# A change to a kernel

A Trainium2 kernel in raw Bass. Each change is traced through the code before it is run; then its result is given, and at the end why.

## The inputs

The reference program's inputs, by name, type and shape:

~~~text
L0_attn_x: float32 [16, 512, 256]
L0_attn_Wq: float32 [256, 256]
L0_attn_bq: float32 [256]
L0_attn_Wk: float32 [256, 256]
L0_attn_bk: float32 [256]
L0_attn_Wv: float32 [256, 256]
L0_attn_bv: float32 [256]
L0_attn_Wo: float32 [256, 256]
L0_attn_bo: float32 [256]
L0_attn_gamma: float32 [256]
L0_attn_beta: float32 [256]
L0_attn_W1: float32 [256, 1024]
L0_attn_b1: float32 [1024]
L0_attn_W2: float32 [1024, 256]
L0_attn_b2: float32 [256]
L0_ffn_scores: float32 [1024, 8]
L0_ffn_expert_weights: float32 [1024, 2]
L0_ffn_expert_indices: int32 [1024, 2]
L0_ffn_w1: float32 [8, 256, 1024]
L0_ffn_w2: float32 [8, 1024, 256]
L0_ffn_bias: float32 [256]
L0_c: float32 [16, 256]
L0_wmod: float32 [256, 1536]
L1_attn_wq: float32 [256, 256]
L1_attn_wk: float32 [256, 256]
L1_attn_wv: float32 [256, 256]
L1_attn_wo: float32 [256, 256]
L1_attn_bo: float32 [256]
L1_ffn_qw: float32 [256, 256]
L1_ffn_qb: float32 [256]
L1_ffn_kw: float32 [256, 64]
L1_ffn_kb: float32 [64]
L1_ffn_vw: float32 [256, 64]
L1_ffn_vb: float32 [64]
L1_ffn_ow: float32 [256, 256]
L1_ffn_ob: float32 [256]
L1_ffn_gate_w: float32 [256, 8]
L1_ffn_w1: float32 [8, 256, 512]
L1_ffn_w2: float32 [8, 512, 256]
L1_ffn_norm1_w: float32 [256]
L1_ffn_norm2_w: float32 [256]
L1_c: float32 [16, 256]
L1_wmod: float32 [256, 1536]
~~~

## The kernel

This version passes the check below. Parts that the changes do not touch are left out, as marked.

~~~python
from contextlib import ExitStack
import concourse.bass as bass
from concourse import mybir
F32 = mybir.dt.float32
BF16 = mybir.dt.bfloat16
I32 = mybir.dt.int32
U32 = mybir.dt.uint32
ACT = mybir.ActivationFunctionType
ALU = mybir.AluOpType
AX = mybir.AxisListType
P = 128
D = 256
C = D // P
B = 16
S = 512
NT = S // P
T = B * S
PAD = 64
# ... lines 19 to 21 left out
H0, DH0 = 8, 32
SCALE0 = float(DH0) ** -0.5
F0 = 1024
NF0 = F0 // P
# ... lines 26 to 30 left out
HQ, HKV, DHQ = 16, 4, 16
# ... lines 32 to 49 left out
        self.eng, self.sem, self.base, self.per, self.n = eng, sem, base, per, 0
# ... lines 51 to 53 left out
    def settle(self):
        self.eng.wait_ge(self.sem, self.base + self.n)
    def close(self):
        assert self.n == self.per, (self.n, self.per)
def bank(m, i):
    return m.psum[:, i, :]
def tile_maker(nc, ctx):
    def sb(name, shape, dtype=F32):
        return ctx.enter_context(nc.sbuf_tensor(name, shape, dtype))
    return sb
def allocate(nc, ctx):
# ... lines 65 to 67 left out
    sb = tile_maker(nc, ctx)
    m.waits_taken = ctx.enter_context(nc.semaphore("waits_taken"))
    m.x_first = ctx.enter_context(nc.semaphore("x_first"))
    m.x_second = ctx.enter_context(nc.semaphore("x_second"))
# ... lines 72 to 77 stand in the diff
    m.x = sb("x", [P, T // P * D])
    m.ident = sb("ident", [P, P])
# ... lines 80 to 83 left out
    m.gate_rows = sb("gate_rows", [P, 4, D])
# ... lines 85 to 87 left out
    m.meanvar = sb("meanvar", [P, 2 * NT, 2])
    m.var_eps = sb("var_eps", [P, 2 * NT])
    m.newton = sb("newton", [P, 2 * NT])
    m.rstd = sb("rstd", [P, 2 * NT])
    m.xn = sb("xn", [P, NT, D])
    return m
def mixer_weights(nc, m, ctx):
    sb = tile_maker(nc, ctx)
# ... lines 96 to 107 left out
def take_wait(eng, m):
    eng.sem_inc(m.waits_taken, 1)
def emit_rsqrt(dve, step, m, out, var, eps, n, last=None):
# ... lines 111 to 116 left out
        step(dve.scalar_tensor_tensor(out=h, in0=out, scalar=-0.5, in1=out, op0=ALU.mult, op1=ALU.mult))
# ... lines 118 to 126 left out
def emit_layernorm(dve, step, m, tiles, ready, tile_wait=None, free_wait=None, out=None):
    for t in range(NT):
        if tile_wait:
            tile_wait(t)
        step(dve.bn_stats(m.bn[:, t, :], tiles[t]))
    step.settle()
    take_wait(dve, m)
    for t in range(NT):
        step(dve.bn_aggr(m.meanvar[:, t, :], m.bn[:, t, :]))
    step.settle()
    emit_rsqrt(dve, step, m, m.rstd[:, 0:NT], m.meanvar[:, 0:NT, 1], LN_EPS, NT)
    if free_wait:
        free_wait()
    for t in range(NT):
        dve.tensor_scalar((out or m.xn)[:, t, :], tiles[t], m.meanvar[:, t, 0:1], m.rstd[:, t:t + 1],
                          ALU.subtract, ALU.mult).then_inc(ready, 1)
LN_STEPS = 2 * NT + 11
def emit_rms_scale(dve, step, m, tiles, eps, tile_wait=None):
# ... lines 145 to 166 left out
def setup_block(nc, m, I, mods_dram):
    ctx = ExitStack()
    with nc.cleanup_on_exit(), ctx:
        def sb(name, shape, dtype=F32):
            return ctx.enter_context(nc.sbuf_tensor(name, shape, dtype))
        def sem(name):
            return nc.alloc_semaphore(name=name)
        cond = sb("cond", [B, 2, D])
        wmod = sb("wmod", [P, 2, C, 6 * D])
        expc = sb("expc", [B, 2, D])
        silu = sb("silu", [B, 2, D])
# ... lines 178 to 185 stand in the diff
        constants = sem("constants")
        exp_done = sem("exp_done")
# ... lines 188 to 193 left out
        rows_ready = sem("rows_ready")
# ... lines 195 to 197 left out
        block = ctx.enter_context(nc.Block())
        @block.sync
# ... lines 200 to 206 stand in the diff
            for b in range(B):
                sp.dma_start(xs[:, b, :, :], xv[b])\
                    .then_inc(m.x_first if b < 2 else m.x_second if b < 4 else m.x_rest, 16)
# ... lines 210 to 217 stand in the diff
        def _(pool):
            pool.memset(m.ident[:, :], 0.0).then_inc(zeroed, 1)
            pool.memset(m.ident_bf[:, :], 0.0).then_inc(zeroed, 1)
            pool.memset(m.band_mask[:, :, :, :], 0.0).then_inc(zeroed, 1)
            pool.memset(m.ones_col[:, :], 1.0).then_inc(constants, 1)
            pool.wait_ge(zeroed, 3)
# ... lines 224 to 227 left out
            pool.affine_select(out=w, in_=w, compare_op=ALU.is_ge, fill=NEG, base=0, pattern=[[0, 6], [1, D]],
                               channel_multiplier=-1).then_inc(zeroed, 1)
            pool.wait_ge(zeroed, 4)
            pool.affine_select(out=w, in_=w, compare_op=ALU.is_ge, fill=NEG, base=2 * PAD, pattern=[[0, 6], [-1, D]],
                               channel_multiplier=1).then_inc(zeroed, 1)
            pool.wait_ge(zeroed, 5)
# ... lines 234 to 236 left out
            pool.affine_select(out=m.band_mask[:, 2, :, :], in_=m.band_mask[:, 2, :, :], compare_op=ALU.is_ge,
                               fill=NEG, base=PAD + P - 1, pattern=[[0, 2], [-1, D]], channel_multiplier=0)\
                .then_inc(constants, 1)
        @block.scalar
        def _(act):
# ... lines 242 to 248 stand in the diff
            step = Steps(dve, step_s, 0, 0)
            dve.wait_ge(exp_done, 1)
# ... lines 251 to 260 left out
            for layer in (0, 1):
                dve.wait_ge(mod_done, NBLK * (layer + 1))
# ... lines 263 to 274 left out
                step(dve.tensor_scalar(gates, gates, 0.25, None, ALU.max))
                step.settle()
# ... lines 277 to 282 stand in the diff
                        .then_inc(rows_ready, 1)
                else:
                    dve.tensor_tensor(rows[:, 1, 1, :], rows[:, 1, 0, :], bias_rows[:, 2, :], ALU.mult)\
                        .then_inc(rows_ready, 1)
                    dve.memset(rows[:, 1, 3, :], 0.0).then_inc(rows_ready, 1)
                    dve.tensor_copy(rows[:, 1, 4, :], mod[:, 1, 4, :]).then_inc(rows_ready, 1)
                    dve.tensor_tensor(rows[:, 1, 5, :], mod[:, 1, 3, :], bias_rows[:, 3, :], ALU.add)\
                        .then_inc(rows_ready, 1)
            for layer in (0, 1):
                dve.wait_ge(cols_done, layer + 1)
                dve.tensor_copy((m.mod_cols0, m.mod_cols1)[layer][:, :, :, :].rearrange("p s c b -> p (s c b)"),
                                bank(m, 6 + layer)[:, 0:4 * C * B]).then_inc(mod_ready, 1)
        @block.tensor
        def _(pe):
# ... lines 297 to 304 left out
            for layer in (0, 1):
                pe.wait_ge(wmod_in[layer], 16)
                for n in range(NBLK):
                    for c in range(C):
                        mm = pe.matmul(bank(m, NBLK * layer + n)[0:B, :], condT[:, layer, c, :],
# ... lines 310 to 316 stand in the diff
                        mm = pe.transpose(bank(m, 6 + layer)[:, j:j + B], mod[:, layer, slot, c * P:(c + 1) * P],
                                          m.ident[0:B, 0:B])
                mm.then_inc(cols_done, 1)
def local_weights(nc, m, ctx):
    sb = tile_maker(nc, ctx)
    m.wq0, m.wk0, m.wv0, m.wo0 = (sb(n, [P, C, D]) for n in ("wq0", "wk0", "wv0", "wo0"))
# ... lines 323 to 329 stand in the diff
def load_local_weights(sp, m, I):
    for tile, k in ((m.wq0, "Wq"), (m.wk0, "Wk"), (m.wv0, "Wv"), (m.wo0, "Wo")):
        sp.dma_start(tile[:, :, :], I[f"L0_attn_{k}"].rearrange("(c p) n -> p c n", p=P)).then_inc(m.local_w_in, 16)
    for tile, k in ((m.bq0, "bq"), (m.bk0, "bk"), (m.gamma0, "gamma"), (m.beta0, "beta"), (m.b1_0, "b1")):
# ... lines 334 to 346 stand in the diff
def local_attention_block(nc, m, I, mods_dram, padded_dram):
    ctx = ExitStack()
    with nc.cleanup_on_exit(), ctx:
        def sem(name):
            return nc.alloc_semaphore(name=name)
        sb = tile_maker(nc, ctx)
        hT = sb("hT", [P, 2, C, PAD + S])
        qT = sb("qT", [P, 2, C, S])
# ... lines 355 to 371 stand in the diff
        zero_filled = sem("a_zero_filled")
        zeroed = sem("a_zeroed")
        bq_ready = sem("a_bq_ready")
        rows_in = sem("a_rows_in")
        norm2_s = sem("a_second_norm_steps")
        stats_s = sem("a_resid_stats")
# ... lines 378 to 388 left out
        p_ready = sem("a_probs_ready")
        pT_done = sem("a_probsT_done")
        pT_act = sem("a_probsT_act")
# ... lines 392 to 397 stand in the diff
        rn_ready = sem("a_resid_norm_ready")
        x2_done = sem("a_x2T_done")
# ... lines 400 to 402 left out
        gelu_ready = sem("a_gelu_ready")
# ... lines 404 to 448 stand in the diff
                act.activation(hT[:, par, 0, PAD:PAD + S], bank(m, at), ACT.Identity,
                               bias=m.mod_cols0[:, 0, 0, bass.ds(b, 1)], scale=m.mod_cols0[:, 1, 0, bass.ds(b, 1)])
                act.activation(hT[:, par, 0, 0:PAD], bank(m, at)[:, S - PAD:S], ACT.Identity,
                               bias=m.mod_cols0[:, 0, 0, bass.ds(b, 1)], scale=m.mod_cols0[:, 1, 0, bass.ds(b, 1)])\
                    .then_inc(hT_act, 1)
            def queries(b, par, at):
                for c in range(C):
                    act.wait_ge(q_done, b * C + c + 1)
# ... lines 457 to 467 stand in the diff
                    act.wait_ge(pT_done, b * (4 * NT) + 4 * t + j + 1)
                    act.activation(probsT[:, j:8:4, :, :],
                                   bank(m, j).rearrange("p (i k q) -> p i k q", i=2, k=2), ACT.Copy).then_inc(pT_act, 1)
            def mlp_input(b, at):
                act.wait_ge(x2_done, b * C + 1)
                act.activation(x2T[:, 0, :], bank(m, at), ACT.Identity, bias=m.beta0[:, 0:1],
                               scale=m.gamma0[:, 0:1]).then_inc(x2_act, 1)
            def gelus(b, first, at):
                for f in range(first, first + 4):
                    act.wait_ge(up_done, b * NF0 + f + 1)
                    act.activation(actT[:, f, :], bank(m, spare(at + f - first)), ACT.Gelu, bias=m.b1_0[:, f:f + 1])\
                        .then_inc(gelu_ready, 1)
            def body(b, par, prev=True, cur=True, nxt=True):
                if cur:
                    exps(b, 0)
                    copy_probsT(b, 0)
                if nxt:
                    modulate(b + 1, 1 - par, spare(2))
                    queries(b + 1, 1 - par, (spare(4), spare(5)))
                if cur:
                    exps(b, 1)
                if prev:
                    mlp_input(b - 1, spare(7))
                if cur:
                    copy_probsT(b, 1)
                if prev:
                    gelus(b - 1, 0, 10)
                if cur:
                    exps(b, 2)
                    copy_probsT(b, 2)
                if prev:
                    gelus(b - 1, 4, 17)
                if cur:
                    exps(b, 3)
                    copy_probsT(b, 3)
# ... lines 503 to 510 left out
            body(B - 1, 1, nxt=False)
            body(B, 0, cur=False, nxt=False)
# ... lines 513 to 519 stand in the diff
                dve.tensor_scalar(hT[:, par, 1, PAD:PAD + S], bank(m, at), m.mod_cols0[:, 1, 1, bass.ds(b, 1)],
                                  m.mod_cols0[:, 0, 1, bass.ds(b, 1)], ALU.mult, ALU.add)
                dve.tensor_scalar(hT[:, par, 1, 0:PAD], bank(m, at)[:, S - PAD:S],
# ... lines 523 to 541 left out
            def copy_probsT(b, t):
                for j in (1, 3):
# ... lines 544 to 561 stand in the diff
                for t in range(NT):
                    step(dve.bn_aggr(m.meanvar[:, t, :], bn2[:, t, :]))
# ... lines 564 to 570 stand in the diff
                dve.wait_ge(x2_done, b * C + C)
                dve.tensor_scalar(x2T[:, 1, :], bank(m, at), m.gamma0[:, 1:2], m.beta0[:, 1:2], ALU.mult, ALU.add)\
# ... lines 573 to 579 stand in the diff
                dve.wait_ge(y_done, b * NT + t + 1)
                dve.tensor_tensor(scaled[:, t, :], bank(m, at)[:, 0:D], m.gate_rows[:, 0, :], ALU.mult)\
                    .then_inc(scaled_ready, 1)
            def body(b, par, first=False, second=False, third=False, cur=True, nxt=True, norm=True):
                prev = not first
                prev2 = prev and not second
                if cur:
                    row_max(b, 0)
                if prev:
                    normalise(b - 1, 3)
                if prev2:
# ... lines 591 to 602 stand in the diff
                if prev2:
                    gate(b - 2, 3, spare(6), not third)
                if prev:
# ... lines 606 to 612 stand in the diff
                if nxt:
# ... lines 614 to 620 stand in the diff
                    row_max(b, 3)
                    normalise(b, 2)
                if nxt:
                    values(b + 1, 1 - par, (spare(21), spare(22)))
                if prev:
# ... lines 626 to 632 stand in the diff
            dve.wait_ge(m.x_first, 32)
# ... lines 634 to 647 left out
            body(B, 0, cur=False, nxt=False, norm=False)
            gate(B - 1, 2, 5)
            gate(B - 1, 3, 7)
# ... lines 651 to 657 stand in the diff
                    mm = pe.transpose(bank(m, at)[:, t * P:(t + 1) * P], m.xn[:, t, c * P:(c + 1) * P], m.ident[:, :])
# ... lines 659 to 671 left out
            def scores(b, t, par, first=False):
# ... lines 673 to 679 left out
                for j in range(4):
                    pe.matmul(bank(m, j), m.ident_bf[:, :],
                              m.band_mask[:, variant, :, :].rearrange("p r k -> p (r k)"), start=True, stop=False,
                              skip_group_check=True)
                for i in range(2):
                    for j in range(4):
                        mm = pe.matmul(bank(m, j)[:, i * 2 * P:(i + 1) * 2 * P],
                                       qT[32 * j:32 * j + DH0, par, i, t * P:(t + 1) * P],
                                       kT[32 * j:32 * j + DH0, par, i, t * P:(t + 2) * P], start=False, stop=True,
                                       skip_group_check=True)
                mm.then_inc(s_done, 1)
            def transpose_probs(b, t):
                for j in range(4):
                    pe.wait_ge(p_ready, b * (4 * NT) + 4 * t + j + 1)
# ... lines 694 to 698 left out
            def weigh_values(b, t, par, first=False):
                if t == 0:
                    pe.wait_ge(v_ready, b * 2 + 2)
                if not first:
                    pe.wait_ge(o_ready, b * NT + t)
                pe.wait_ge(pT_act, b * (2 * NT) + 2 * t + 2)
                pe.wait_ge(pT_dve, b * (2 * NT) + 2 * t + 2)
                for c in range(C):
                    for k in range(2):
                        for j in range(4):
                            h = 4 * c + j
# ... lines 710 to 734 stand in the diff
                    mm = pe.matmul(bank(m, at), m.w1_0[:, c, f * P:(f + 1) * P], x2T[:, c, :],
                                   start=(c == 0), stop=(c == C - 1))
# ... lines 737 to 747 stand in the diff
            def gated(b, t):
                pe.wait_ge(scaled_ready, b * NT + t + 1)
            def resid_of(b, t):
                pe.wait_ge(r_ready, b * NT + t + 1)
            def body(b, par, first=False, second=False, cur=True, nxt=True):
                prev = not first
                prev2 = prev and not second
# ... lines 755 to 763 left out
                if prev:
                    if prev2:
# ... lines 766 to 772 stand in the diff
                    transpose_hidden(b + 1, 0, spare(2))
                    if prev2:
# ... lines 775 to 794 left out
                if prev:
                    for c in range(C):
                        if nxt:
                            pe.wait_ge(q_ready, (b + 1) * C + c + 1)
                        elif c == 0:
# ... lines 800 to 811 stand in the diff
                    up(0, spare(10))
                    up(1, spare(11))
# ... lines 814 to 823 left out
                if nxt:
# ... lines 825 to 833 left out
                    project_inputs(m.wk0, 1, 1 - par, spare(15), k_done)
                if cur:
# ... lines 836 to 842 stand in the diff
                            pe.wait_ge(k_ready, (b + 1) * C + j + 1)
# ... lines 844 to 867 left out
                if prev:
                    gelu_of(b - 1, 7)
                    down(0, spare(23))
                if cur:
# ... lines 872 to 878 stand in the diff
                    down(1, spare(25))
# ... lines 880 to 904 left out
def routed_experts_block(nc, m, I, mods_dram):
# ... lines 906 to 908 left out
    ctx = ExitStack()
    with ctx:
        def sem(name):
            return ctx.enter_context(nc.semaphore(name))
        sb = tile_maker(nc, ctx)
# ... lines 914 to 916 left out
        actT = sb("actT_e", [P, 2, NF0, S])
# ... lines 918 to 927 left out
        rows_in = sem("b_rows_in")
# ... lines 929 to 940 left out
        bias_added = sem("b_bias_added")
# ... lines 942 to 944 left out
        def load_rows(sp, b):
            sp.dma_start(m.gate_rows[:, :, :], mods_dram[0, bass.ds(b, 1), 0:4, :].rearrange("a s d -> (a s) d")
                         .partition_broadcast(P)).then_inc(rows_in, 16)
# ... lines 948 to 982 left out
        def _(pool):
            pool.iota(expert_i[:, :], [[1, E]], base=0, channel_multiplier=0).then_inc(iota_ready, 1)
            pool.wait_ge(xn_ready, NG * NT)
            with pool.Fori(0, B) as b:
                pool.wait_ge(rows_in, b * 16 + 16)
                take_wait(pool, m)
                xb = m.x[:, bass.ds(b * (NT * D), NT * D)].rearrange("p (t d) -> p t d", t=NT)
# ... lines 990 to 1087 left out
def wait_from(eng, sem, value):
    if not (isinstance(value, int) and value <= 0):
        eng.wait_ge(sem, value)
def mixer_block(nc, m, I, mods_dram, stack_dram, padded_dram, src_dram):
    ctx = ExitStack()
    with ctx:
        def sem(name):
            return ctx.enter_context(nc.semaphore("c_" + name))
        sb = tile_maker(nc, ctx)
# ... lines 1097 to 1101 left out
        before = sb("before", [P, P], BF16)
# ... lines 1103 to 1105 left out
        xn = m.xn
        hT = sb("hT1", [P, C, S])
# ... lines 1108 to 1117 left out
        scaled = sb("scaled1", [P, NT, D])
# ... lines 1119 to 1125 left out
        negmax = sb("negmax1", [P, NT, HQ])
# ... lines 1127 to 1132 left out
        resid = sb("resid1", [P, NT, D])
        src = sb("src", [P, NT, D])
        bn1, bn2, bnr = (sb(n, [P, NT, 6]) for n in ("bn_x", "bn_x2", "bn_r"))
# ... lines 1136 to 1160 left out
        rows_in = sem("rows_in")
# ... lines 1162 to 1203 left out
        bias_added = sem("bias_added")
        scaled_ready = sem("scaled_ready")
# ... lines 1206 to 1236 left out
        r_ready = sem("resid_ready")
# ... lines 1238 to 1255 left out
        def x_tile(b, t):
            return m.x[:, bass.ds(b * (NT * D) + t * D, D)]
# ... lines 1258 to 1268 left out
            def load_rows(b):
                wait_from(sp, scaled_ready, b * 2)
                take_wait(sp, m)
                wait_from(sp, bias_added, b * NT)
                take_wait(sp, m)
                sp.dma_start(m.gate_rows[:, 0:2, :], mods_dram[1, bass.ds(b, 1), 0:2, :]
                             .rearrange("a s d -> (a s) d").partition_broadcast(P)).then_inc(rows_in, 16)
# ... lines 1276 to 1320 left out
            def body(b, par, part):
                if part(2):
                    load_rows(b + 2)
                if part(0):
                    max_rows(b, 2)
                if part(0):
                    load_h2_rows(b)
                if part(1):
                    store_keys(b + 1)
                if part(1):
                    store_first(b + 1)
                if part(1):
                    load_stack(b + 1, 0)
                if part(1):
                    load_stack(b + 1, 1)
                if part(0):
                    max_rows(b, 3)
                if part(1):
                    max_rows(b + 1, 0)
                if part(1):
                    store_second(b + 1)
                if part(1):
                    load_stack(b + 1, 2)
                if part(-1):
                    store_src(b - 1)
                if part(1):
                    load_stack(b + 1, 3)
                if part(1):
                    max_rows(b + 1, 1)
# ... lines 1350 to 1396 left out
            def add_branch(b, j):
                pool.wait_ge(scaled_ready, b * 2 + j + 1)
                pool.wait_ge(bias_added, b * NT + NT)
                take_wait(pool, m)
                for t in (2 * j, 2 * j + 1):
                    pool.tensor_tensor(x_tile(b, t), x_tile(b, t), scaled[:, t, :], ALU.add).then_inc(x_ready, 1)
# ... lines 1403 to 1427 left out
            def hidden_rows(b, par):
                step = Steps(pool, h2row_s, b * (3 * NT), 3 * NT)
                wait_from(pool, src_ready, b * NT)
                pool.wait_ge(h2rows_in, b * 16 + 16)
                pool.wait_ge(xn2_ready, b * NT + NT)
                take_wait(pool, m)
                for t in range(NT):
                    step(pool.tensor_tensor(resid[:, t, :], x_tile(b, t), mv2[:, par, t, 0:1].to_broadcast([P, D]),
                                            ALU.subtract))
                step.settle()
                take_wait(pool, m)
                for t in range(NT):
                    step(pool.tensor_tensor(resid[:, t, :], resid[:, t, :],
                                            rstd2[:, par, t:t + 1].to_broadcast([P, D]), ALU.mult))
                step.settle()
                take_wait(pool, m)
                for t in range(NT):
                    step(pool.tensor_tensor(resid[:, t, :], resid[:, t, :], m.gate_rows[:, 2, :], ALU.mult))
                step.settle()
                take_wait(pool, m)
                for t in range(NT):
                    pool.tensor_tensor(resid[:, t, :], resid[:, t, :], m.gate_rows[:, 3, :], ALU.add)\
                        .then_inc(h2row_ready, 1)
                step.close()
# ... lines 1452 to 1749 left out
            def second_norm(b, par, j):
                if j == 0:
                    dve.wait_ge(rstd2_ready, b + 1)
                    wait_from(dve, hT_done, (b + 2) * C if not isinstance(b, int) else min(b + 2, B) * C)
                    take_wait(dve, m)
                for t in (2 * j, 2 * j + 1):
                    dve.tensor_scalar(xn[:, t, :], x_tile(b, t), mv2[:, par, t, 0:1], rstd2[:, par, t:t + 1],
                                      ALU.subtract, ALU.mult).then_inc(xn2_ready, 1)
# ... lines 1758 to 1834 left out
            def residual(b, j):
                if j == 0:
                    dve.wait_ge(h2row_ready, b * NT + NT)
                    take_wait(dve, m)
                dve.wait_ge(r_done, b * 2 + j + 1)
                dve.tensor_tensor(resid[:, 2 * j:2 * j + 2, :], halves(bank(m, RB)), resid[:, 2 * j:2 * j + 2, :],
                                  ALU.add).then_inc(r_ready, 1)
# ... lines 1842 to 2341 left out
def experts_block(nc, m, I, padded_dram, expert_out):
    U = 2 * CT
    ctx = ExitStack()
    with ctx:
        def sem(name):
            return ctx.enter_context(nc.semaphore("d_" + name))
        sb = tile_maker(nc, ctx)
# ... lines 2349 to 2352 left out
        actT = sb("actT_x", [P, NF1, S])
# ... lines 2354 to 2373 left out
            def load_rows(i, u):
                sp.dma_start(xe[:, u % 2, :, :], padded_dram[bass.ds((i * U + u) * S, S), :]
                             .rearrange("(t p) d -> p t d", p=P)).then_inc(x_in[u % 2], 16)
# ... lines 2377 to 2438 left out
                def transpose(u):
                    pe.wait_ge(x_in[u % 2], i * (16 * CT) + 16 * (u // 2) + 16)
                    for t in range(NT):
                        for c in range(C):
                            mm = pe.transpose(bank(m, c)[:, t * P:(t + 1) * P], xe[:, u % 2, t, c * P:(c + 1) * P],
                                              m.ident[:, :])
                    mm.then_inc(xT_done, 1)
# ... lines 2446 to 2474 left out
def combine_block(nc, m, I, mods_dram, src_dram, expert_out, out):
    ctx = ExitStack()
    with ctx:
        def sem(name):
            return ctx.enter_context(nc.semaphore("e_" + name))
        sb = tile_maker(nc, ctx)
# ... lines 2481 to 2485 left out
        got = sb("got", [P, 2, NT, TOPK, D])
# ... lines 2487 to 2499 left out
        CHUNK = NT * D
        @block.sync
        def _(sp):
            sp.dma_start(n2w[:, :], I["L1_ffn_norm2_w"].partition_broadcast(P)).then_inc(n2w_in, 16)
            with sp.Fori(0, B // 2) as i:
                for u in range(2):
# ... lines 2506 to 2508 left out
                    sp.dma_start(gate2[:, u, :], mods_dram[1, bass.ds(2 * i + u, 1), 2:3, :]
                                 .rearrange("a s d -> (a s d)").partition_broadcast(P)).then_inc(src_in[u], 16)
# ... lines 2511 to 2536 left out
        def _(dve):
            dve.sem_inc(used, 2)
            dve.wait_ge(n2w_in, 16)
            with dve.Fori(0, B // 2) as i:
# ... lines 2541 to 2562 left out
                for u in range(2):
# ... lines 2564 to 2568 left out
                    xb = m.x[:, bass.ds((2 * i + u) * CHUNK, CHUNK)]
                    dve.tensor_tensor(xb, xb, z[:, u, :, :].rearrange("p t d -> p (t d)"), ALU.add)\
# ... lines 2571 to 2577 stand in the diff
    expert_out = nc.dram_tensor("expert_out", (E * CAP, D), F32, kind="Internal").ap()
    src_dram = nc.dram_tensor("src_rows", (T, D), F32, kind="Internal").ap()
    ctx = ExitStack()
# ... lines 2581 to 2609 left out
~~~

## The check

Each version is built for the chip and then run in the instruction-level simulator with its race detector on. The run must end, and the outputs must be finite and agree with the reference within bounds. A version can fail by a data race, a semaphore race, a deadlock, NaN or inf, wrong values, a read of memory that it has not written, or a refusal by the build. The simulator fills memory that was never written with NaN and refuses most reads of bytes that still belong to an earlier tile. The race detector takes semaphore waits and drains, with what follows from them, as order. Queue order serves between TensorE's matmuls and transposes, except in the row-tile case below; on another engine it does not order a compute instruction's write after an earlier compute instruction's read, whatever the distance. It also counts as data races, when nothing orders them, two engines on one PSUM bank and 32-partition quadrant, reads included; two matmuls from different row tiles of one tiling mode into one bank and quadrant; and two Pool instructions in which different Q7 cores both read or both write the same 16 partitions, the cores being counted from each operand's start partition. A wait on an engine's compute instruction covers its earlier compute instructions. Most reads of SBUF or PSUM bytes last written under another tensor's name are refused, padding included.

## Change 1, to the kernel above

~~~diff
--- before.py
+++ after.py
@@ -72,6 +72,7 @@
     m.local_w_in = ctx.enter_context(nc.semaphore("local_w_in"))
     m.norm0_s = ctx.enter_context(nc.semaphore("first_norm_steps"))
     m.xn0_ready = ctx.enter_context(nc.semaphore("first_norm_ready"))
+    m.xn0_read = ctx.enter_context(nc.semaphore("first_norm_read"))
     m.x_rest = ctx.enter_context(nc.semaphore("x_rest"))
     m.mixer_w_in = ctx.enter_context(nc.semaphore("mixer_w_in"))
     m.psum = ctx.enter_context(nc.psum_tensor("psum", [P, 8, 512], F32))
@@ -178,8 +179,8 @@
         condT = sb("condT", [P, 2, C, B])
         mod = sb("mod", [B, 2, 6, D])
         sign = sb("sign", [B, 2, 2, D])
-        rows = sb("rows", [B, 2, 6, D])
-        bias_rows = sb("bias_rows", [B, 4, D])
+        rows = sb("rows", [B, 2, 7, D])
+        bias_rows = sb("bias_rows", [B, 7, D])
         cond_in = sem("cond_in")
         wmod_in = [sem("wmod_in0"), sem("wmod_in1")]
         zeroed = sem("zeroed")
@@ -200,7 +201,8 @@
         def _(sp):
             for layer in (0, 1):
                 sp.dma_start(cond[:, layer, :], I[f"L{layer}_c"]).then_inc(cond_in, 16)
-            for i, n in enumerate(("L0_attn_b2", "L0_ffn_bias", "L1_attn_bo", "L1_ffn_ob")):
+            for i, n in enumerate(("L0_attn_b2", "L0_ffn_bias", "L1_attn_bo", "L1_ffn_ob",
+                                   "L0_attn_beta", "L0_attn_bo", "L0_attn_gamma")):
                 sp.dma_start(bias_rows[:, i, :], I[n].partition_broadcast(B)).then_inc(cond_in, 16)
             xv = I["L0_attn_x"].rearrange("b (t p) d -> b p t d", p=P)
             xs = m.x[:, :].rearrange("p (b t d) -> p b t d", b=B, d=D)
@@ -210,8 +212,8 @@
                 if b == 1:
                     load_local_weights(sp, m, I)
             for layer in (0, 1):
-                n = (4, 6)[layer]
-                sp.wait_ge(rows_ready, (2, 6)[layer])
+                n = (7, 6)[layer]
+                sp.wait_ge(rows_ready, (5, 9)[layer])
                 sp.dma_start(mods_dram[layer, :, 0:n, :], rows[:, layer, 0:n, :]).then_inc(rows_out, 16)
             sp.wait_ge(rows_out, 32)
         @block.gpsimd
@@ -242,7 +244,7 @@
             for layer in (0, 1):
                 act.dma_start(wmod[:, layer, :, :], I[f"L{layer}_wmod"].rearrange("(c p) n -> p c n", p=P))\
                     .then_inc(wmod_in[layer], 16)
-            act.wait_ge(cond_in, 16 * 6)
+            act.wait_ge(cond_in, 16 * 9)
             act.activation(expc[:, :, :], cond[:, :, :], ACT.Exp, scale=-1.0).then_inc(exp_done, 1)
         @block.vector
         def _(dve):
@@ -277,6 +279,13 @@
                 step(dve.tensor_tensor(rows[:, layer, 0:3:2, :], gates, sign[:, layer, :, :], ALU.mult))
                 step.settle()
                 if layer == 0:
+                    step(dve.tensor_tensor(bias_rows[:, 0, :], bias_rows[:, 0, :], bias_rows[:, 4, :], ALU.add))
+                    dve.tensor_copy(rows[:, 0, 4, :], mod[:, 0, 1, :]).then_inc(rows_ready, 1)
+                    dve.tensor_tensor(rows[:, 0, 5, :], mod[:, 0, 0, :], bias_rows[:, 5, :], ALU.add)\
+                        .then_inc(rows_ready, 1)
+                    dve.tensor_tensor(rows[:, 0, 6, :], rows[:, 0, 0, :], bias_rows[:, 6, :], ALU.mult)\
+                        .then_inc(rows_ready, 1)
+                    step.settle()
                     dve.tensor_tensor(rows[:, 0, 1, :], rows[:, 0, 0, :], bias_rows[:, 0, :], ALU.mult)\
                         .then_inc(rows_ready, 1)
                     dve.tensor_tensor(rows[:, 0, 3, :], rows[:, 0, 2, :], bias_rows[:, 1, :], ALU.mult)\
@@ -310,7 +319,7 @@
                                        wmod[:, layer, c, 512 * n:512 * (n + 1)], start=(c == 0), stop=(c == C - 1))
                     mm.then_inc(mod_done, 1)
             for layer in (0, 1):
-                pe.wait_ge(rows_ready, (2, 6)[layer])
+                pe.wait_ge(rows_ready, (5, 9)[layer])
                 for i, slot in enumerate((0, 1, 3, 4)):
                     for c in range(C):
                         j = (i * C + c) * B
@@ -323,7 +332,6 @@
     m.bq0, m.bk0, m.gamma0, m.beta0 = (sb(n, [P, C]) for n in ("bq0", "bk0", "gamma0", "beta0"))
     m.b1_0 = sb("b1_0", [P, NF0])
     m.bv0_rows = sb("bv0_rows", [P, D])
-    m.bo0_rows = sb("bo0_rows", [P, D])
     m.w1_0 = sb("w1_0", [P, C, F0])
     m.band_mask = sb("band_mask", [P, 3, 2, D], BF16)
     m.w2_0 = sb("w2_0", [P, NF0, D])
@@ -334,13 +342,16 @@
         sp.dma_start(tile[:, :], I[f"L0_attn_{k}"].rearrange("(c p) -> p c", p=P),
                      allow_slow_non_contiguous=True).then_inc(m.local_w_in, 16)
     sp.dma_start(m.bv0_rows[:, :], I["L0_attn_bv"].partition_broadcast(P)).then_inc(m.local_w_in, 16)
-    sp.dma_start(m.bo0_rows[:, :], I["L0_attn_bo"].partition_broadcast(P)).then_inc(m.local_w_in, 16)
     sp.dma_start(m.w1_0[:, :, :], I["L0_attn_W1"].rearrange("(c p) f -> p c f", p=P)).then_inc(m.local_w_in, 16)
     sp.dma_start(m.w2_0[:, :, :], I["L0_attn_W2"].rearrange("(f p) d -> p f d", p=P)).then_inc(m.local_w_in, 16)
-LOCAL_LOADS = 13
+LOCAL_LOADS = 12
 def first_norm0(dve, m, b):
     step = Steps(dve, m.norm0_s, b * LN_STEPS, LN_STEPS)
-    emit_layernorm(dve, step, m, [m.x[:, bass.ds(b * (NT * D) + t * D, D)] for t in range(NT)], m.xn0_ready)
+    def rows_read():
+        wait_from(dve, m.xn0_read, b * NT)
+        take_wait(dve, m)
+    emit_layernorm(dve, step, m, [m.x[:, bass.ds(b * (NT * D) + t * D, D)] for t in range(NT)], m.xn0_ready,
+                   None, rows_read)
     step.close()
 def spare(j):
     return 5 + j % 3
@@ -355,17 +366,19 @@
         kT = sb("kT", [P, 2, C, SP_])
         v = sb("v", [P, 2, NT, D])
         bq_scaled = sb("bq_scaled", [P, C])
-        ones = sb("ones", [P, DH0])
         negmax = sb("negmax", [P, H0])
         probs = sb("probs", [P, H0, 2 * P])
         probsT = sb("probsT", [P, H0, 2, P])
-        rz = sb("rz", [P, D])
+        zsum = sb("zsum", [P, 2, H0])
+        rz = sb("rz", [P, 2, H0])
+        z_wide = sb("z_wide", [P, D])
+        gate_gamma = sb("gate_gamma", [P, D])
         attnT = sb("attnT", [P, C, P])
-        resid = sb("resid", [P, NT, D])
+        resid = sb("resid", [P, 2, NT, D])
         x2T = sb("x2T", [P, C, S])
         actT = sb("actT", [P, NF0, S])
         scaled = sb("scaled", [P, NT, D])
-        ZR = 4
+        ZR = 1
         zeros = sb("zeros", [P, ZR * D])
         bn2 = m.bn[:, NT:2 * NT, :]
         zeros_ready = sem("a_zeros_ready")
@@ -392,6 +405,7 @@
         pT_dve = sem("a_probsT_dve")
         o_done = sem("a_attn_done")
         rz_ready = sem("a_row_recip")
+        z_ready = sem("a_row_recip_wide")
         o_ready = sem("a_attn_ready")
         r_done = sem("a_resid_done")
         r_ready = sem("a_resid_ready")
@@ -404,45 +418,106 @@
         y_done = sem("a_y_done")
         scaled_ready = sem("a_scaled_ready")
         x_added = sem("a_x_added")
-        bias_added = sem("a_bias_added")
+        norm_rows_in = sem("a_norm_rows_in")
+        hidden_s = sem("a_hidden_scaled")
+        hidden_ready = sem("a_hidden_rows_ready")
+        rn_scaled = sem("a_resid_norm_scaled")
+        rn_shifted = sem("a_resid_norm_shifted")
+        rn_added = sem("a_resid_norm_added")
         block = ctx.enter_context(nc.Block())
-        def load_rows(sp, b):
-            sp.dma_start(m.gate_rows[:, 0:2, :], mods_dram[0, bass.ds(b, 1), 0:2, :].rearrange("a s d -> (a s) d")
-                         .partition_broadcast(P)).then_inc(rows_in, 16)
         @block.sync
         def _(sp):
-            load_rows(sp, 0)
+            def load_norm_rows(b):
+                wait_from(sp, hidden_ready, b * NT)
+                take_wait(sp, m)
+                sp.dma_start(m.gate_rows[:, 2:4, :], mods_dram[0, bass.ds(b, 1), 4:6, :].rearrange("a s d -> (a s) d")
+                             .partition_broadcast(P)).then_inc(norm_rows_in, 16)
+            def load_gate_rows(b):
+                wait_from(sp, scaled_ready, b * NT)
+                take_wait(sp, m)
+                wait_from(sp, rn_added, b * NT)
+                take_wait(sp, m)
+                sp.dma_start(m.gate_rows[:, 0:2, :], mods_dram[0, bass.ds(b, 1), 0:2, :].rearrange("a s d -> (a s) d")
+                             .partition_broadcast(P)).then_inc(rows_in, 16)
+                sp.dma_start(gate_gamma[:, :], mods_dram[0, bass.ds(b, 1), 6, :].rearrange("a d -> (a d)")
+                             .partition_broadcast(P)).then_inc(rows_in, 16)
+            load_norm_rows(0)
+            load_gate_rows(0)
+            load_norm_rows(1)
             sp.wait_ge(zeros_ready, 1)
             for r in range(0, E * CAP, P * ZR):
                 sp.dma_start(padded_dram[r:r + P * ZR, :].rearrange("(p r) d -> p (r d)", p=P), zeros[:, :])\
                     .then_inc(zero_filled, 16)
-            with sp.Fori(1, B) as b:
-                sp.wait_ge(scaled_ready, b * NT)
-                sp.wait_ge(bias_added, b)
-                load_rows(sp, b)
+            with sp.Fori(1, B - 1) as b:
+                load_gate_rows(b)
+                load_norm_rows(b + 1)
+            load_gate_rows(B - 1)
             sp.wait_ge(zero_filled, 16 * (E * CAP // (P * ZR)))
         @block.gpsimd
         def _(pool):
             pool.memset(zeros[:, :], 0.0).then_inc(zeros_ready, 1)
-            pool.memset(ones[:, :], 1.0).then_inc(zeroed, 1)
             pool.memset(kT[:, :, :, :], 0.0).then_inc(zeroed, 1)
-            with pool.Fori(0, B) as b:
+            def hidden_rows(b, par):
+                pool.wait_ge(norm_rows_in, b * 16 + 16)
                 pool.wait_ge(m.xn0_ready, b * NT + NT)
-                pool.wait_ge(rows_in, b * 16 + 16)
+                wait_from(pool, rn_added, (b - 1) * NT)
                 take_wait(pool, m)
-                xb = m.x[:, bass.ds(b * (NT * D), NT * D)].rearrange("p (t d) -> p t d", t=NT)
-                pool.tensor_tensor(xb, xb, m.gate_rows[:, 1:2, :].to_broadcast([P, NT, D]), ALU.add)\
-                    .then_inc(bias_added, 1)
-                pool.wait_ge(bias_added, b + 1)
-                for t in range(NT):
-                    pool.wait_ge(scaled_ready, b * NT + t + 1)
-                    take_wait(pool, m)
-                    x_tile = m.x[:, bass.ds(b * (NT * D) + t * D, D)]
-                    pool.tensor_tensor(x_tile, x_tile, scaled[:, t, :], ALU.add).then_inc(x_added, 1)
+                for t in range(NT):
+                    pool.tensor_tensor(resid[:, par, t, :], m.xn[:, t, :], m.gate_rows[:, 2, :], ALU.mult)\
+                        .then_inc(m.xn0_read, 1)
+                pool.wait_ge(m.xn0_read, b * NT + NT)
+                take_wait(pool, m)
+                for t in range(NT):
+                    pool.tensor_tensor(resid[:, par, t, :], resid[:, par, t, :], m.gate_rows[:, 3, :], ALU.add)\
+                        .then_inc(hidden_ready, 1)
+            def x_tile(b, t):
+                return m.x[:, bass.ds(b * (NT * D) + t * D, D)]
+            def add_norm(b, par):
+                pool.wait_ge(rows_in, b * 32 + 32)
+                pool.wait_ge(x2_done, b * C + C)
+                take_wait(pool, m)
+                for t in range(NT):
+                    pool.tensor_tensor(resid[:, par, t, :], resid[:, par, t, :], gate_gamma[:, :], ALU.mult)\
+                        .then_inc(rn_scaled, 1)
+                pool.wait_ge(rn_scaled, b * NT + NT)
+                take_wait(pool, m)
+                for t in range(NT):
+                    pool.tensor_tensor(resid[:, par, t, :], resid[:, par, t, :], m.gate_rows[:, 1, :], ALU.add)\
+                        .then_inc(rn_shifted, 1)
+                pool.wait_ge(rn_shifted, b * NT + NT)
+                take_wait(pool, m)
+                for t in range(NT):
+                    pool.tensor_tensor(x_tile(b, t), x_tile(b, t), resid[:, par, t, :], ALU.add).then_inc(rn_added, 1)
+            def add_branch(b, t):
+                pool.wait_ge(scaled_ready, b * NT + t + 1)
+                pool.wait_ge(rn_added, b * NT + NT)
+                take_wait(pool, m)
+                pool.tensor_tensor(x_tile(b, t), x_tile(b, t), scaled[:, t, :], ALU.add).then_inc(x_added, 1)
+            def body(b, par, prev=True, prev2=True, nxt=True):
+                if prev2:
+                    add_branch(b - 2, 2)
+                    add_branch(b - 2, 3)
+                if prev:
+                    add_norm(b - 1, 1 - par)
+                if nxt:
+                    hidden_rows(b + 1, 1 - par)
+                if prev:
+                    add_branch(b - 1, 0)
+                    add_branch(b - 1, 1)
+            hidden_rows(0, 0)
+            body(0, 0, prev=False, prev2=False)
+            body(1, 1, prev2=False)
+            with pool.Fori(1, B // 2 - 1) as i:
+                for u in range(2):
+                    body(2 * i + u, u)
+            body(B - 2, 0)
+            body(B - 1, 1, nxt=False)
+            body(B, 0, nxt=False)
+            body(B + 1, 1, prev=False, nxt=False)
         @block.scalar
         def _(act):
             act.wait_ge(m.local_w_in, 16 * LOCAL_LOADS)
-            act.wait_ge(zeroed, 2)
+            act.wait_ge(zeroed, 1)
             act.wait_ge(bq_ready, 1)
             def modulate(b, par, at):
                 act.wait_ge(hT_done, b * C + 1)
@@ -457,11 +532,13 @@
                     act.activation(qT[:, par, c, :], bank(m, at[c]), ACT.Identity, bias=bq_scaled[:, c:c + 1],
                                    scale=SCALE0).then_inc(q_ready, 1)
             def exps(b, t):
+                wait_from(act, rz_ready, b * NT + t - 1)
+                take_wait(act, m)
                 act.wait_ge(max_ready, b * NT + t + 1)
                 for j in range(4):
                     for i, h in enumerate((j, j + 4)):
                         ins = act.activation(probs[:, h, :], bank(m, j)[:, i * 2 * P:(i + 1) * 2 * P], ACT.Exp,
-                                             bias=negmax[:, h:h + 1])
+                                             bias=negmax[:, h:h + 1], accum_out=zsum[:, t % 2, h:h + 1])
                     ins.then_inc(p_ready, 1)
             def copy_probsT(b, t):
                 for j in (0, 2):
@@ -513,7 +590,7 @@
         @block.vector
         def _(dve):
             dve.wait_ge(m.local_w_in, 16 * LOCAL_LOADS)
-            dve.wait_ge(zeroed, 2)
+            dve.wait_ge(zeroed, 1)
             dve.tensor_scalar(bq_scaled[:, :], m.bq0[:, :], SCALE0, None, ALU.mult).then_inc(bq_ready, 1)
             def modulate(b, par, at):
                 dve.wait_ge(hT_done, b * C + C)
@@ -544,18 +621,27 @@
                     dve.wait_ge(pT_done, b * (4 * NT) + 4 * t + j + 1)
                     dve.tensor_copy(probsT[:, j:8:4, :, :],
                                     bank(m, j).rearrange("p (i k q) -> p i k q", i=2, k=2)).then_inc(pT_dve, 1)
+            def invert(b, t):
+                dve.wait_ge(p_ready, b * (4 * NT) + 4 * t + 4)
+                wait_from(dve, o_done, b * NT + t - 1)
+                take_wait(dve, m)
+                dve.reciprocal(rz[:, t % 2, :], zsum[:, t % 2, :]).then_inc(rz_ready, 1)
             def normalise(b, t):
                 dve.wait_ge(o_done, b * NT + t + 1)
-                dve.reciprocal(rz[:, :], bank(m, 4)[:, D:2 * D]).then_inc(rz_ready, 1)
-                dve.wait_ge(rz_ready, b * NT + t + 1)
-                dve.tensor_tensor(attnT[:, :, :].rearrange("p c q -> p (c q)"), bank(m, 4)[:, 0:D], rz[:, :], ALU.mult)\
-                    .then_inc(o_ready, 1)
-            def residual(b, t, at):
+                dve.tensor_copy(z_wide[:, :], bank(m, 4)[:, D:2 * D]).then_inc(z_ready, 1)
+                dve.wait_ge(z_ready, b * NT + t + 1)
+                dve.tensor_tensor(attnT[:, :, :].rearrange("p c q -> p (c q)"), bank(m, 4)[:, 0:D], z_wide[:, :],
+                                  ALU.mult).then_inc(o_ready, 1)
+            def residual(b, t, at, par):
+                if t == 0:
+                    dve.wait_ge(hidden_ready, b * NT + NT)
+                    take_wait(dve, m)
                 dve.wait_ge(r_done, b * NT + t + 1)
-                dve.tensor_tensor(resid[:, t, :], bank(m, at)[:, 0:D], m.bo0_rows[:, :], ALU.add).then_inc(r_ready, 1)
+                dve.tensor_tensor(resid[:, par, t, :], bank(m, at)[:, 0:D], resid[:, par, t, :], ALU.add)\
+                    .then_inc(r_ready, 1)
                 dve.wait_ge(r_ready, b * NT + t + 1)
-                dve.bn_stats(bn2[:, t, :], resid[:, t, :]).then_inc(stats_s, 1)
-            def second_norm(b):
+                dve.bn_stats(bn2[:, t, :], resid[:, par, t, :]).then_inc(stats_s, 1)
+            def second_norm(b, par):
                 step = Steps(dve, norm2_s, b * (LN_STEPS - NT), LN_STEPS - NT)
                 dve.wait_ge(stats_s, b * NT + NT)
                 take_wait(dve, m)
@@ -564,7 +650,7 @@
                 step.settle()
                 emit_rsqrt(dve, step, m, m.rstd[:, 0:NT], m.meanvar[:, 0:NT, 1], LN_EPS, NT)
                 for t in range(NT):
-                    dve.tensor_scalar(m.xn[:, t, :], resid[:, t, :], m.meanvar[:, t, 0:1], m.rstd[:, t:t + 1],
+                    dve.tensor_scalar(resid[:, par, t, :], resid[:, par, t, :], m.meanvar[:, t, 0:1], m.rstd[:, t:t + 1],
                                       ALU.subtract, ALU.mult).then_inc(rn_ready, 1)
                 step.close()
             def mlp_input(b, at):
@@ -573,7 +659,7 @@
                     .then_inc(x2_dve, 1)
             def gate(b, t, at, earlier=True):
                 if t == 0:
-                    dve.wait_ge(rows_in, b * 16 + 16)
+                    dve.wait_ge(rows_in, b * 32 + 32)
                 if earlier:
                     dve.wait_ge(x_added, (b - 1) * NT + t + 1)
                     take_wait(dve, m)
@@ -591,12 +677,13 @@
                     gate(b - 2, 2, spare(0), not third)
                 if cur:
                     copy_probsT(b, 0)
+                    invert(b, 0)
                 if prev:
-                    residual(b - 1, 3, spare(1))
+                    residual(b - 1, 3, spare(1), 1 - par)
                 if nxt:
                     modulate(b + 1, 1 - par, spare(3))
                 if prev:
-                    second_norm(b - 1)
+                    second_norm(b - 1, 1 - par)
                 if cur:
                     row_max(b, 1)
                     normalise(b, 0)
@@ -606,7 +693,8 @@
                     mlp_input(b - 1, spare(8))
                 if cur:
                     copy_probsT(b, 1)
-                    residual(b, 0, spare(9))
+                    invert(b, 1)
+                    residual(b, 0, spare(9), par)
                 if cur:
                     row_max(b, 2)
                     normalise(b, 1)
@@ -614,7 +702,8 @@
                     keys(b + 1, 1 - par, (spare(14), spare(15)))
                 if cur:
                     copy_probsT(b, 2)
-                    residual(b, 1, spare(16))
+                    invert(b, 2)
+                    residual(b, 1, spare(16), par)
                 if norm:
                     first_norm0(dve, m, b + 2)
                 if cur:
@@ -626,7 +715,8 @@
                     gate(b - 1, 0, spare(23), not second)
                 if cur:
                     copy_probsT(b, 3)
-                    residual(b, 2, spare(24))
+                    invert(b, 3)
+                    residual(b, 2, spare(24), par)
                 if prev:
                     gate(b - 1, 1, spare(25), not second)
             modulate(0, 0, 6)
@@ -651,7 +741,7 @@
         @block.tensor
         def _(pe):
             pe.wait_ge(m.local_w_in, 16 * LOCAL_LOADS)
-            pe.wait_ge(zeroed, 2)
+            pe.wait_ge(zeroed, 1)
             def transpose_hidden(b, c, at):
                 pe.wait_ge(m.xn0_ready, b * NT + NT)
                 for t in range(NT):
@@ -710,25 +800,23 @@
                             pe.matmul(bank(m, 4)[DH0 * j:DH0 * (j + 1), c * P:(c + 1) * P],
                                       v[:, par, (t + k) % NT, h * DH0:(h + 1) * DH0], probsT[:, h, k, :],
                                       start=(k == 0), stop=(k == 1))
+                pe.wait_ge(rz_ready, b * NT + t + 1)
                 for c in range(C):
-                    for k in range(2):
-                        for j in range(4):
-                            mm = pe.matmul(bank(m, 4)[DH0 * j:DH0 * (j + 1), D + c * P:D + (c + 1) * P],
-                                           ones[:, :], probsT[:, 4 * c + j, k, :], start=(k == 0), stop=(k == 1))
+                    mm = pe.transpose(bank(m, 4)[:, D + c * P:D + (c + 1) * P],
+                                      rz[:, t % 2, 4 * c:4 * c + 4].rearrange("p (h a) -> p h a", a=1)
+                                      .to_broadcast([P, 4, DH0]), m.ident[:, :])
                 mm.then_inc(o_done, 1)
-            def project(b, t, par, at):
+            def project(b, t, at):
                 pe.wait_ge(o_ready, b * NT + t + 1)
                 for c in range(C):
-                    pe.matmul(bank(m, at)[:, 0:D], attnT[:, c, :], m.wo0[:, c, :], start=(c == 0), stop=False,
-                              skip_group_check=True)
-                for c in range(C):
-                    mm = pe.matmul(bank(m, at)[:, c * P:(c + 1) * P], hT[:, par, c, PAD + t * P:PAD + (t + 1) * P],
-                                   m.ident[:, :], start=False, stop=True, skip_group_check=True)
+                    mm = pe.matmul(bank(m, at)[:, 0:D], attnT[:, c, :], m.wo0[:, c, :], start=(c == 0),
+                                   stop=(c == C - 1))
                 mm.then_inc(r_done, 1)
-            def transpose_x2(b, c, at):
+            def transpose_x2(b, c, at, par):
                 pe.wait_ge(rn_ready, b * NT + NT)
                 for t in range(NT):
-                    mm = pe.transpose(bank(m, at)[:, t * P:(t + 1) * P], m.xn[:, t, c * P:(c + 1) * P], m.ident[:, :])
+                    mm = pe.transpose(bank(m, at)[:, t * P:(t + 1) * P], resid[:, par, t, c * P:(c + 1) * P],
+                                      m.ident[:, :])
                 mm.then_inc(x2_done, 1)
             def up(f, at):
                 for c in range(C):
@@ -737,11 +825,8 @@
                 mm.then_inc(up_done, 1)
             def down(t, at):
                 for f in range(NF0):
-                    pe.matmul(bank(m, at)[:, 0:D], actT[:, f, t * P:(t + 1) * P], m.w2_0[:, f, :], start=(f == 0),
-                              stop=False, skip_group_check=True)
-                for c in range(C):
-                    mm = pe.matmul(bank(m, at)[:, c * P:(c + 1) * P], x2T[:, c, t * P:(t + 1) * P], m.ident[:, :],
-                                   start=False, stop=True, skip_group_check=True)
+                    mm = pe.matmul(bank(m, at)[:, 0:D], actT[:, f, t * P:(t + 1) * P], m.w2_0[:, f, :],
+                                   start=(f == 0), stop=(f == NF0 - 1))
                 mm.then_inc(y_done, 1)
             def gelu_of(b, f):
                 pe.wait_ge(gelu_ready, b * NF0 + f + 1)
@@ -766,7 +851,7 @@
                         gated(b - 2, 1)
                     else:
                         pe.wait_ge(v_ready, b * 2 + 2)
-                    project(b - 1, 3, 1 - par, spare(1))
+                    project(b - 1, 3, spare(1))
                 if nxt:
                     if prev2:
                         gated(b - 2, 0)
@@ -800,12 +885,12 @@
                             resid_of(b - 1, 3)
                         else:
                             gated(b - 2, 0)
-                        transpose_x2(b - 1, c, spare(7 + c))
+                        transpose_x2(b - 1, c, spare(7 + c), 1 - par)
                 if cur:
                     transpose_probs(b, 1)
                     if prev2:
                         gated(b - 2, 3)
-                    project(b, 0, par, spare(9))
+                    project(b, 0, spare(9))
                 if prev:
                     pe.wait_ge(x2_act, b)
                     pe.wait_ge(x2_dve, b)
@@ -836,7 +921,7 @@
                     transpose_probs(b, 2)
                     if prev:
                         gelu_of(b - 1, 3)
-                    project(b, 1, par, spare(16))
+                    project(b, 1, spare(16))
                 if prev:
                     for j in range(2):
                         if nxt:
@@ -872,7 +957,7 @@
                     transpose_probs(b, 3)
                     if nxt:
                         pe.wait_ge(v_ready, (b + 1) * 2 + 1)
-                    project(b, 2, par, spare(24))
+                    project(b, 2, spare(24))
                 if prev:
                     if nxt:
                         pe.wait_ge(v_ready, (b + 1) * 2 + 2)
@@ -2571,7 +2656,7 @@
                         .then_inc(x_ready, 1)
                 step.close()
 def build_program(nc, I, out):
-    mods_dram = nc.dram_tensor("mods", (2, B, 6, D), F32, kind="Internal").ap()
+    mods_dram = nc.dram_tensor("mods", (2, B, 7, D), F32, kind="Internal").ap()
     stack_dram = (nc.dram_tensor("q_stacks", (K_SCORE, HQ, S), BF16, kind="Internal").ap(),
                   nc.dram_tensor("k_stacks", (K_SCORE, HKV, S), BF16, kind="Internal").ap())
     padded_dram = nc.dram_tensor("padded", (E * CAP, D), F32, kind="Internal").ap()
~~~

### Trace

1. Hunks in order.
   - New semaphore `m.xn0_read`.
   - Setup: `rows` grows to 7 slots and `bias_rows` to 7. Three more loads go on `cond_in` (16*9). `rows_ready` thresholds become 5 and 9. New rows 4, 5, 6 are written for layer 0.
   - `bo0_rows` goes and `LOCAL_LOADS` becomes 12.
   - `first_norm0` gains a wait on `xn0_read`.
   - Local tiles: `ones` goes; `zsum`, `rz` [P,2,8], `z_wide` and `gate_gamma` come; `resid` is doubled; `ZR` = 1.
   - Sync: `load_norm_rows` fills `gate_rows[2:4]`. `load_gate_rows` fills `gate_rows[0:2]` and `gate_gamma`.
   - Pool: `hidden_rows`, `add_norm`, `add_branch` and a software-pipelined body. `zeroed` drops to 1.
   - Scalar: `exps` writes `zsum` through `accum_out`.
   - Vector: `invert`, a new `normalise`, `residual` and `second_norm` on `resid[par]`, `gate` on 32 per batch.
   - Tensor: bank 4's right half comes from transposes of `rz`; `project` and `down` lose their identity matmuls.
   - `mods_dram` has 7 slots.

2. Setup counts. Layer 0 increments `rows_ready` for rows 4, 5, 6, 1, 3, which is 5. Layer 1 increments it for rows 1, 3, 4, 5, giving 9. The `cond_in` loads are 2 + 7 = 9, matching `16 * 9`. The sum `bias_rows[0] + bias_rows[4]` is a step, and `step.settle()` stands before row 1 reads it. Slots 0 to 6 are all written before `rows[:, 0, 0:7, :]` is sent out. Layer 1 sends only 0:6, so its unwritten slot 6 is not read.

3. Arithmetic of the moved terms. Row 6 is gate times gamma, and row 1 is gate times (b2 + beta). `add_norm` therefore adds gate*(norm*gamma + beta + b2), which covers the identity matmul removed from `down`. Row 5 is shift + bo and row 4 is the scale slot, which `modulate` also uses as scale, so `hidden_rows` replaces the hT identity matmul and `bo0_rows`. The sums agree.

4. Row sums. `exps(b, t)` writes `zsum[:, t % 2]` after `rz_ready` reaches b*4+t-1, so the invert of t-2 has read that slot. `invert` waits for `p_ready` b*16+4t+4, all four pairs. It then waits for `o_done` b*4+t-1, so PE has finished reading `rz` of t-2. PE waits for `rz_ready` b*4+t+1 before the transposes. The broadcast [P,4,32] gives row 32j+d of column block c the value rz[q, 4c+j], matching head 4c+j in `attnT`. Can `z_wide` be overwritten under its reader? PE's `o_ready` wait before the next weighing precedes the next `o_done`, which closes that.

5. `resid` slots. `hidden_rows(n)` waits for `rn_added` (n-1)*4, so `add_norm(n-2)`, the same parity, is finished. `add_norm` waits for `x2_done` b*2+2, after PE's transposes of that slot. The vector engine waits for `hidden_ready` b*4+4 at t == 0. Those orders hold.

6. Space. The local block changes by about -1024 (`bo0_rows`) -128 (`ones`) -960 (`rz`) +64 (`zsum`) +1024 (`z_wide`) +1024 (`gate_gamma`) +4096 (`resid`) -3072 (`zeros`) = +1024 bytes. Several allocations are left out, so no total can be formed. Setup grows by 5 KiB per partition in its own scope.

7. First trips of the new loads. Sync runs `load_norm_rows(0)` and `load_gate_rows(0)` with no waits, then `load_norm_rows(1)`, which waits for `hidden_ready` 4. Pool's `hidden_rows(0, 0)` needs `norm_rows_in` 16 and `xn0_ready` 4, and gives `xn0_read` 4 and `hidden_ready` 4. Load 1 then brings `norm_rows_in` to 32, and pool `body(0)` runs `hidden_rows(1, 1)`: `xn0_read` 8. The vector engine's `first_norm0(2)` in `body(0)` waits for 2*4 = 8. That trip passes.

8. Next trip: who loads norm rows 2? `hidden_rows(2, 0)` in pool `body(1)` waits for `norm_rows_in` 2*16+16 = 48. That third load is `load_norm_rows(b + 1)` with b = 1 in `sp.Fori(1, B - 1)`. It stands behind `load_gate_rows(1)` on the same queue, whose first wait is `wait_from(sp, scaled_ready, b * NT)`, so `scaled_ready` >= 4.

9. Where does `scaled_ready` reach 4? Gates of batch 0 run on the vector engine as `gate(b - 1, 0)` and `gate(b - 1, 1)` late in `body(1)`. `gate(b - 2, 2)` and `gate(b - 2, 3)` run under `if prev2:` in `body(2)`. The argument `not third` confirms that batch 0's last two gates belong to the third body. So 4 is reached only inside vector `body(2)`.

10. Does vector `body(1)` get that far? After `residual(b, 1, spare(16), par)` it runs `first_norm0(dve, m, b + 2)`, that is batch 3. Its `free_wait` is `wait_from(dve, m.xn0_read, b * NT)` with b = 3: `xn0_read` >= 12. Only `hidden_rows` 0, 1 and 2 can give 12, since each adds four increments after its wait for the norm rows. The ring is:
   - vector `body(1)` waits for pool `hidden_rows(2)`;
   - pool waits for `norm_rows_in` 48;
   - sync waits for `scaled_ready` 4;
   - `scaled_ready` 4 needs vector `body(2)`, behind the blocked instruction.

11. Could left-out lines open the ring? Lines 634 to 647 hold the calls of the first bodies. Unless `norm` were off there, batch 3's norm stands in `body(1)`; the loop bodies repeat the pattern in any case. For general n, `first_norm0(n + 1)` in `body(n - 1)` needs norm rows n, behind gate rows n-1, which need `gate(n - 2, 3)` in `body(n)`. The old code had no such ring: the gate-row load waited for `scaled_ready` too, but `first_norm0` waited for nothing from Pool.

12. Remaining places. `rows_in` rises by 32 per batch, and both readers wait for b*32+32. The next pair of loads waits for `scaled_ready` and `rn_added` of the earlier batch. The `zeroed` waits of 1 match the one memset left. `zeros_ready` guards the fill, whose count uses the same `ZR`. No unordered access was found before the ring.

13. Weighing. The row-sum path, `resid` parity and setup counts hold. The wait cycle over `xn0_read`, `norm_rows_in` and `scaled_ready` depends on no timing, because each link is program order on a queue or a count with one producer. It should be met at the second batch, before any output is complete. The forecast is a hang.

Verdict before the run: it deadlocks (chance of passing: 4 in 100).

### Result

The version was refused by the build.

~~~text
AssertionError: matmul: the stationary operand (lhsT) lowers to [[16, 128], [1, 4], [0, 32]], which must be a [K, M] pattern with exactly one free dimension (got 3 dims including the partition dim); slice or rearrange lhsT so its free dims merge (the compiler back end: "RHS AP can only have one free dimension")
  line 741, in local_attention_block: @block.tensor
  line 978, in _: body(0, 0, first=True)
  line 868, in body: weigh_values(b, 0, par, first)
  line 805, in weigh_values: mm = pe.transpose(bank(m, 4)[:, D + c * P:D + (c + 1) * P],
~~~

## Trying a fix

The message names the stationary operand of the `pe.transpose` in `weigh_values`: `[[16, 128], [1, 4], [0, 32]]`. `rz` has 2*8 = 16 elements per partition; four heads at step 1, each repeated 32 times at step 0, are two free dimensions that cannot merge, and one is allowed. Change 1's broadcast of `rz[:, t % 2, 4 * c:4 * c + 4]` set this off; trace step 4 checked only its values. A repair must keep a single free dimension: one matmul per head against `m.ident`, with that head's column repeated 32 times into its own 32 partitions, as the value matmuls are placed. A widened `rz` would cost space. The refusal came before any run, so the ring of steps 8 to 10 stands too: norm rows b+1 must be loaded before gate rows b.

~~~diff
--- before.py
+++ after.py
@@ -450,6 +450,6 @@
                     .then_inc(zero_filled, 16)
             with sp.Fori(1, B - 1) as b:
+                load_norm_rows(b + 1)
                 load_gate_rows(b)
-                load_norm_rows(b + 1)
             load_gate_rows(B - 1)
             sp.wait_ge(zero_filled, 16 * (E * CAP // (P * ZR)))
@@ -803,7 +803,9 @@
                 pe.wait_ge(rz_ready, b * NT + t + 1)
                 for c in range(C):
-                    mm = pe.transpose(bank(m, 4)[:, D + c * P:D + (c + 1) * P],
-                                      rz[:, t % 2, 4 * c:4 * c + 4].rearrange("p (h a) -> p h a", a=1)
-                                      .to_broadcast([P, 4, DH0]), m.ident[:, :])
+                    for j in range(4):
+                        h = 4 * c + j
+                        mm = pe.matmul(bank(m, 4)[DH0 * j:DH0 * (j + 1), D + c * P:D + (c + 1) * P],
+                                       rz[:, t % 2, h:h + 1].to_broadcast([P, DH0]), m.ident[:, :],
+                                       start=True, stop=True)
                 mm.then_inc(o_done, 1)
             def project(b, t, at):
~~~

Each stationary pattern becomes [[16, 128], [0, 32]], one free dimension, and the eight products fill the same 128 partitions and 256 columns. Norm rows 2 now wait only for `hidden_ready` 8, so `first_norm0(3)` can pass; later norm loads stand behind gates that the vector body issues before its norm. No tile grows. The risks are a refusal of the zero step, the unknown space total, and a race that the refusal hid. Chance of passing: 66 in 100.

The patched version passed the check.

The run confirms that the build takes a zero-step stationary operand with one free dimension and that the patched version passes; it was not run on a chip. The patch cures the fault and keeps the change, giving up two transposes for eight matmuls per query tile. The swap of the two loads was not tested alone, so the run does not show that the ring would have hung.

## Why change 1 failed

The deciding rule comes from the message: a stationary operand has one free dimension, so steps 1 and 0 over separate counts cannot stand together in it. Before the change, the row sums used `ones[:, :]`, a plain tile of 32 columns, as the stationary operand of each matmul, so no broadcast view reached the matrix engine there.

On a chip. The build refuses this version, so no program exists and nothing reaches a chip.

The trace in hindsight. Step 4 went wrong. It reads "The broadcast [P,4,32] gives row 32j+d of column block c the value rz[q, 4c+j]", so for this operand it checks which value lands where, and does not ask whether the matrix engine accepts it. The printed transposes of `m.xn` and of `resid` take a plain slice of 128 columns; lowering the view by hand would have raised the question.

Step 13 repeated the fault of step 4 by saying that the row-sum path holds, and it forecast the ring although a refused build precedes any hang. The ring of steps 8 to 11 was not run. The patched version does not have it, since `load_norm_rows(b + 1)` now stands before `load_gate_rows(b)` in the loop. That the ring was in change 1 also rests on lines 634 to 647, which are left out and hold the calls of the first vector bodies: the try's words that it stands hold only if `norm` is on in `body(1)` or in the later bodies. The sums of step 6 and the counts of step 2 recount correctly.

To carry over. When a change gives a transpose or matmul a rearranged or broadcast stationary operand, lower it to step and count pairs and check that the free dimensions merge into one, before checking the values it carries.
